# A change to a kernel

A Trainium2 kernel in raw Bass. Each change is traced through the code before it is run; then its result is given, and at the end why.

## The inputs

From the reference program:

~~~python
kernel_name = 'mk_seq_preln_d1_jaxref_r8_6dc7f8'
~~~

The reference program's inputs, by name, type and shape:

~~~text
L0_attn_x: float32 [32, 256, 128]
L0_attn_conv_w: float32 [3, 128]
L0_attn_W_bc: float32 [128, 32]
L0_attn_b_bc: float32 [32]
L0_attn_W_dt: float32 [128, 8]
L0_attn_b_dt: float32 [8]
L0_attn_W_dtp: float32 [8, 128]
L0_attn_b_dtp: float32 [128]
L0_attn_A_log: float32 [128, 16]
L0_attn_Dcoeff: float32 [128]
L0_ffn_ln1_g: float32 [128]
L0_ffn_ln1_b: float32 [128]
L0_ffn_w1: float32 [512, 128]
L0_ffn_b1: float32 [512]
L0_ffn_ln2_g: float32 [512]
L0_ffn_ln2_b: float32 [512]
L0_ffn_w2: float32 [128, 512]
L0_ffn_b2: float32 [128]
~~~

## The kernel

This version passes the check below. Parts that the changes do not touch are left out, as marked.

~~~python
from contextlib import ExitStack
import concourse.bass as bass
import concourse.mybir as mybir
F32 = mybir.dt.float32
BF16 = mybir.dt.bfloat16
ALU = mybir.AluOpType
ACT = mybir.ActivationFunctionType
AX = mybir.AxisListType
P = 128
SEQ = 256
NSTATE = 16
DSUB = P // NSTATE
CHUNK = 512
NB = CHUNK // SEQ
TT = CHUNK // P
QUAD = 4
BLOCKS = P // DSUB
PAIRS = BLOCKS // 2
ROUNDS_I = BLOCKS // QUAD
HID = 512
HC = HID // P
PARTS = 3
DRIVE_BANKS = 3
DECAYS = 8
DECAY_SLOTS = tuple(
    {0: (2, 3), 1: (4, 5), 2: (6, 7), 11: (), 12: (), 13: (), 14: (), 15: (16, 17)}.get(k, (k + 5,))
    for k in range(BLOCKS))
EPS = 1e-5
SETUP_FIRST, SETUP_DVE = 7, 22
HIDDEN_BANK = (2, 0, 1, 2)
RINT = 1.5 * 2.0 ** 23
COLS = {}
_at = 0
for _name, _n in (("conv", 3), ("bB", 1), ("bC", 1), ("bdtp", 1), ("D", 1), ("g1", 1), ("lb1", 1),
                  ("b1", HC), ("g2", HC), ("lb2", HC), ("Alog", BLOCKS),
                  ("wB", P), ("wC", P), ("w1T", HID), ("w2T", HID)):
    COLS[_name] = (_at, _n)
    _at += _n
NCOLS = _at
def drive_bank(k):
    return k % DRIVE_BANKS if k < BLOCKS - 1 else 1
def drive_before(k):
    for back in range(1, BLOCKS + 1):
        if drive_bank((k - back) % BLOCKS) == drive_bank(k):
            return back
class Item:
    def __init__(self, base, i=None):
        self.base, self.i = base, i
    def __add__(self, n):
        return Item(self.base + n, self.i)
    def times(self, per, plus):
        v = per * self.base + plus
        return v if self.i is None else self.i * (2 * per) + v
    def halves(self, per, plus):
        v = per * (self.base // 2) + plus
        return v if self.i is None else self.i * per + v
def wait(eng, sem, value):
    if isinstance(value, int) and value <= 0:
        return
    eng.wait_ge(sem, value)
def preln_ssm_ffn(nc, x, cols, dt_rows, b2_row, out, n_chunks):
    ctx = ExitStack()
    def sb(name, shape, dt=F32):
        return ctx.enter_context(nc.sbuf_tensor(name, shape, dt))
    def pb(name):
        return ctx.enter_context(nc.psum_tensor(name, [P, CHUNK], F32))
    def sem(name):
        return ctx.enter_context(nc.semaphore(name))
    with ctx:
        consts = sb("consts", [P, NCOLS])
        dtw = sb("dtw", [8, 2 * P + 1])
        b2r = sb("b2r", [1, P])
        ident = sb("ident", [P, P])
        ones = sb("ones", [P, P])
# ... lines 75 to 77 left out
        spread = sb("spread", [P, ROUNDS_I, P], BF16)
        gather = sb("gather", [P, ROUNDS_I, 32])
# ... lines 80 to 82 left out
        w_pre = sb("w_pre", [P, P])
        b_pre = sb("b_pre", [P, 1])
        wq = sb("wq", [P, 2, HID])
        wsum = sb("wsum", [P, 2])
        wscale = sb("wscale", [P, 4])
# ... lines 88 to 92 left out
        def col(name):
            a, n = COLS[name]
            return consts[:, a:a + n]
# ... lines 96 to 102 left out
        zT = sb("zT", [P, 2, NB, SEQ + 2])
# ... lines 104 to 113 left out
        decay = sb("decay", [P, DECAYS, CHUNK])
# ... lines 115 to 130 left out
        wtmp = hid[:, 0:2, :]
        lb2m = hid_sq[:, 0].rearrange("p (c n) -> p c n", c=HC)
        dt_ps = pb("dt_ps")
        driven = [pb(f"driven{n}") for n in range(DRIVE_BANKS)]
        y_ps = pb("y_ps")
        side = [pb("side0"), pb("side1"), pb("side2")]
        s_consts = sem("consts_loaded")
        s_pool = sem("pool_setup")
        s_dve = sem("dve_setup")
        s_pe = sem("pe_setup")
        s_act = sem("act_setup")
        s_xf = [sem("xf_loaded0"), sem("xf_loaded1")]
        s_xb = sem("xb_loaded")
# ... lines 144 to 164 left out
        LAST = n_chunks - 1
        def chunk(view, item):
            if item.i is None:
                return view[item.base]
            return view[bass.ds(item.times(1, 0), 1)].rearrange("c p n d -> p (c n) d")
        def live(s, stage):
            return s.i is not None or 0 <= s.base + stage <= LAST
        FRONT, COEF, SCAN, BACK, FFN, TAIL = 2, 1, 0, -1, -2, -3
        LOOP_START = 1 - TAIL
        def steps(setup_rest, step, eng):
            for s in range(-FRONT, 0):
                step(Item(s))
            setup_rest()
            for s in range(0, LOOP_START):
                step(Item(s))
            rounds = (n_chunks - FRONT - LOOP_START) // 2
            with eng.Fori(0, rounds) as i:
                for par in (0, 1):
                    step(Item(LOOP_START + par, i))
            for s in range(LOOP_START + 2 * rounds, n_chunks - TAIL):
                step(Item(s))
        block = ctx.enter_context(nc.Block())
        @block.sync
        def _(sp):
            for q in (0, 1):
                sp.sem_inc(s_out[q], 16)
            def load_front(h):
                q = h.base % 2
                wait(sp, s_z, h.times(1, -1))
                sp.dma_start(xf[:, q], chunk(x_v, h)).then_inc(s_xf[q], 16)
            sp.dma_start(consts[:, :], cols).then_inc(s_consts, 16)
            sp.dma_start(dtw[:, :], dt_rows).then_inc(s_consts, 16)
            sp.dma_start(b2r[:, :], b2_row).then_inc(s_consts, 16)
            def store(h):
                wait(sp, s_res, h.times(1, 1))
                sp.dma_start(chunk(out_v, h), ob[:, h.base % 2]).then_inc(s_out[h.base % 2], 16)
            def step(s):
                h = s + COEF
                qh = h.base % 2
                def stack_part(part, ready):
                    wait(sp, ready, h.times(1, 1))
                    for j in range(QUAD):
                        sp.dma_start(stacked[32 * part:32 * part + 32, qh, j],
                                     parts[32 * j:32 * j + 32, part]).then_inc(s_stack[qh], 16)
                if live(s, FRONT):
                    load_front(s + FRONT)
                if live(s, COEF):
                    wait(sp, s_ips, h.times(BLOCKS, -BLOCKS))
                    stack_part(0, s_hi)
                if live(s, SCAN):
                    wait(sp, s_x2, s.times(1, 0))
                    sp.dma_start(xb[:, :, :], chunk(x_v, s)).then_inc(s_xb, 16)
                if live(s, TAIL - 1):
                    store(s + (TAIL - 1))
                if live(s, COEF):
                    stack_part(1, s_mid)
                    stack_part(2, s_lo)
            steps(lambda: None, step, sp)
            store(Item(LAST))
            for q in (0, 1):
                sp.wait_ge(s_out[q], 16 + 16 * (n_chunks // 2))
        @block.gpsimd
        def _(pool):
            g = nc.gpsimd
# ... lines 229 to 233 left out
            g.memset(pick_sum[:, :, :], 0.0)
            g.memset(avg[:, :], 1.0 / HID).then_inc(s_pool, 1)
            pool.wait_ge(s_pool, 1)
            for n in range(2):
                g.memset(pick_sum[:, n, 16 * n:16 * n + 16], 1.0)
            g.affine_select(out=ident[:, :], in_=ident[:, :], compare_op=ALU.not_equal, fill=1.0,
                            base=0, pattern=[[-1, P]], channel_multiplier=1).then_inc(s_pool, 1)
            v = spread[0:96, :, :].rearrange("p i (n c) -> p i n c", c=DSUB)
            for part in range(PARTS):
                g.affine_select(out=v, in_=v, compare_op=ALU.not_equal, fill=1.0, base=-32 * part,
                                pattern=[[-DSUB, ROUNDS_I], [0, NSTATE], [-1, DSUB]],
                                channel_multiplier=1).then_inc(s_pool, 1)
                pool.wait_ge(s_pool, 3 + part)
            flat = gather[:, :, :].rearrange("p i d -> p (i d)")
            for n in range(NSTATE):
                for i in range(ROUNDS_I):
                    a = 32 * i + DSUB * i
                    w = flat[:, a:a + DSUB]
                    last = g.affine_select(out=w, in_=w, compare_op=ALU.not_equal, fill=1.0,
                                           base=-DSUB * n, pattern=[[-1, DSUB]], channel_multiplier=1)
                last.then_inc(s_pool, 1)
                pool.wait_ge(s_pool, 3 + PARTS + n)
            def step(s):
                q = s.base % 2
                h_n, h_c, h_b, h_t = s + FRONT, s + COEF, s + BACK, s + TAIL
                qt = h_t.base % 2
                def rstd_norm():
                    wait(pool, s_fstat, h_n.times(5, 5))
                    wait(pool, s_z, h_n.times(1, 0))
                    g.tensor_tensor(rstd_f[:, :], mom_f[:, 6], minus_half[:, :], ALU.pow).then_inc(s_frstd, 1)
                def rstd_back():
                    wait(pool, s_bstat, h_b.times(5, 5))
                    wait(pool, s_zz, h_b.times(1, 0))
                    g.tensor_tensor(rstd_b[:, :], mom_b[:, 6], minus_half[:, :], ALU.pow).then_inc(s_brstd, 1)
                def rstd_tail():
                    wait(pool, s_tstat, h_t.times(4, 4))
                    wait(pool, s_res, h_t.times(1, 0))
                    g.tensor_tensor(rstd_t[:, :], mom_t[:, 4], minus_half[:, :], ALU.pow).then_inc(s_trstd, 1)
                def low_part():
                    wait(pool, s_rest, h_c.times(1, 1))
                    wait(pool, s_mid, h_c.times(1, 1))
                    g.tensor_tensor(parts[:, 2], rest[:, :, :], parts[:, 1], ALU.subtract).then_inc(s_lo, 1)
                def residual_const():
                    wait(pool, s_res, h_t.times(1, 0))
                    wait(pool, s_x2, h_t.times(1, 1))
                    g.tensor_tensor(x2c[:, :, :], x2[:, qt],
                                    const_row[:, :].unsqueeze(1).broadcast_to([P, TT, P]),
                                    ALU.add).then_inc(s_x2c, 1)
                if live(s, FRONT):
                    rstd_norm()
                for pair in range(PAIRS):
                    if live(s, SCAN):
                        wait(pool, s_state, s.times(BLOCKS, 2 * pair + 2))
                        if pair % 2 == 0:
                            wait(pool, s_sum, s.times(ROUNDS_I, pair // 2 + 1 - 4))
                        if pair == 0:
                            wait(pool, s_c, s.times(1, 1))
                        g.tensor_tensor(
                            gated[:, pair // 2, 2 * (pair % 2):2 * (pair % 2) + 2, :],
                            state[:, pair % 4, :, :],
                            C_rep[:, q, :].unsqueeze(1).broadcast_to([P, 2, CHUNK]),
                            ALU.mult).then_inc(s_gated, 1)
                    if pair == 1 and live(s, TAIL):
                        residual_const()
                    if pair == 3 and live(s, COEF):
                        low_part()
                    if pair == 3 and live(s, BACK):
                        rstd_back()
                    if pair == 5 and live(s, TAIL):
                        rstd_tail()
            steps(lambda: pool.wait_ge(s_dve, SETUP_DVE), step, pool)
        @block.scalar
        def _(act):
            a = nc.scalar
            EXP_LN = "natural_log_exp_and_others"
            act.preload_act_table_set(EXP_LN)
            act.wait_ge(s_consts, 48)
            a.activation(neg_a[:, :], col("Alog"), ACT.Exp).then_inc(s_act, 1)
            act.wait_ge(s_act, 1)
            a.activation(neg_a[:, :], neg_a[:, :], ACT.Copy, scale=-1.0).then_inc(s_act, 1)
            act.wait_ge(s_act, 2)
            def step(s):
                q = s.base % 2
# ... lines 317 to 319 left out
                def exp_block(m, k):
                    wait(act, s_dps, m.times(BLOCKS, k + 1))
                    wait(act, s_state, m.times(BLOCKS, k + 1 - DECAYS))
                    starts = lambda v: v.rearrange("p (b t) -> p b t", b=NB)[:, :, 1:]
                    a.activation(starts(decay[:, k % DECAYS]), starts(dt_ps[:, :]), ACT.Exp,
                                 scale=neg_a[:, k:k + 1]).then_inc(s_decay, 1)
                def pre_parts():
                    wait(act, s_preps, h_f.times(1, 1))
                    wait(act, s_dt, h_f.times(1, 0))
                    a.activation(relu_pre[:, :], side[0][:, :], ACT.Relu, bias=b_pre[:, 0:1])
                    a.activation(soft_pre[:, :], side[0][:, :], ACT.Abs, bias=b_pre[:, 0:1]).then_inc(s_abs, 1)
                def pre_exp():
                    wait(act, s_abs, h_c.times(1, 1))
                    a.activation(soft_pre[:, :], soft_pre[:, :], ACT.Exp, scale=-1.0).then_inc(s_exp, 1)
                def pre_ln():
                    wait(act, s_exp, h_c.times(1, 1))
                    a.activation(ln_pre[:, :], soft_pre[:, :], ACT.Ln, bias=1.0).then_inc(s_ln, 1)
                def copy_B():
                    wait(act, s_bps, h_c.times(1, 1))
                    wait(act, s_driven, h_c.times(BLOCKS, -BLOCKS))
                    a.activation(B_rep[:, qc], side[1][:, :], ACT.Identity, bias=col("bB")).then_inc(s_b, 1)
                def copy_C():
                    wait(act, s_cps, h_c.times(1, 1))
                    wait(act, s_gated, h_c.times(PAIRS, -PAIRS))
                    a.activation(C_rep[:, qc], side[2][:, :], ACT.Identity, bias=col("bC")).then_inc(s_c, 1)
                def hi_part():
                    wait(act, s_dtx, h_c.times(1, 1))
                    if h_c.i is not None or h_c.base > 0:
                        wait(act, s_stack[1 - qc], (h_c + -1).halves(16 * 12, 16 * 12))
                    a.copy(parts[:, 0], drive_in[:, :, :]).then_inc(s_hi, 1)
                def mid_part():
                    wait(act, s_rest, h_c.times(1, 1))
                    a.copy(parts[:, 1], rest[:, :, :]).then_inc(s_mid, 1)
                def copy_y():
                    wait(act, s_sum, h_b.times(ROUNDS_I, ROUNDS_I))
                    wait(act, s_ytps, h_b.times(1, 0))
                    a.copy(y_sb[:, :], y_ps[:, :]).then_inc(s_y, 1)
                def copy_zT():
                    wait(act, s_ztps, h_f.times(1, 1))
                    wait(act, s_skip, h_f.times(1, -1))
                    wait(act, s_dtx, h_f.times(1, -1))
                    a.copy(zT[:, qf, :, 1:SEQ + 1],
                           side[1][:, :].rearrange("p (b t) -> p b t", b=NB)).then_inc(s_zt, 1)
                def copy_zzT():
                    wait(act, s_zztps, h_h.times(1, 1))
                    wait(act, s_h1, h_h.times(HC, 0))
                    a.copy(zzT[:, :], side[1][:, :]).then_inc(s_zzt, 1)
                def silu():
                    wait(act, s_conv, h_f.times(1, 1))
                    wait(act, s_cps, h_f.times(1, 0))
                    a.activation(u[:, :], side[1][:, :], ACT.Silu).then_inc(s_u, 1)
                def gelu(c):
                    wait(act, s_h1, h_h.times(HC, c + 1))
                    if c == 0:
                        wait(act, s_sums, h_h.times(1, 0))
                    a.activation(hid[:, c], side[HIDDEN_BANK[c]][:, :], ACT.Gelu,
                                 bias=bias1[:, c:c + 1]).then_inc(s_gelu, 1)
                def square(n):
                    wait(act, s_gelu, h_t.times(HC, 2 * n + 2))
                    a.activation(hid_sq[:, 2 * n:2 * n + 2], hid[:, 2 * n:2 * n + 2],
                                 ACT.Square).then_inc(s_sq, 1)
                def copy_ffnT():
                    wait(act, s_h2, h_t.times(1, 1))
                    wait(act, s_otps, h_t.times(1, 0))
                    a.copy(ffnT[:, :], side[0][:, :]).then_inc(s_h2c, 1)
                def copy_sums():
                    wait(act, s_sums, h_t.times(1, 1))
                    wait(act, s_means, h_t.times(1, 0))
                    a.copy(sums[:, :], side[1][:, :]).then_inc(s_sumsc, 1)
                for k in range(BLOCKS):
                    exps = [(s + b // BLOCKS, b % BLOCKS) for b in DECAY_SLOTS[k]
                            if live(s, b // BLOCKS)]
                    if exps:
                        exp_block(*exps[0])
                    if k == 0 and live(s, COEF):
                        pre_exp()
                    if k == 1 and live(s, FFN):
# ... lines 397 to 423 left out
                        if live(s, FFN):
                            for c in range(HC):
                                gelu(c)
                        act.preload_act_table_set(EXP_LN)
                    if k == 15 and live(s, FRONT):
                        pre_parts()
            def rest_of_setup():
                act.wait_ge(s_dve, SETUP_DVE)
            act.wait_ge(s_dve, SETUP_FIRST)
            steps(rest_of_setup, step, act)
        @block.vector
        def _(dve):
            v = nc.vector
            done = [0]
            def link(ins):
                done[0] += 1
                ins.then_inc(s_dve, 1)
                dve.wait_ge(s_dve, done[0])
            v.memset(decay[:, :, :], 0.0)
            link(v.memset(zT[:, :, :, :], 0.0))
            dve.wait_ge(s_consts, 48)
            dve.wait_ge(s_pool, 2)
            for n in range(3):
                link(v.tensor_scalar(diag_conv[:, n], ident[:, :], col("conv")[:, n:n + 1], None, ALU.mult))
            link(v.tensor_scalar(diag_D[:, :], ident[:, :], col("D"), None, ALU.mult))
            dve.wait_ge(s_pe, 1)
            link(v.tensor_copy(w_pre[:, :], y_ps[:, 0:P]))
            link(v.tensor_tensor(b_pre[:, :], y_ps[:, P:P + 1], col("bdtp"), ALU.add))
            assert done[0] == SETUP_FIRST
            def rest_of_setup():
                w_raw = consts[:, COLS["w1T"][0]:COLS["w1T"][0] + 2 * HID].rearrange("p (a n) -> p a n", a=2)
                link(v.scalar_tensor_tensor(wtmp, w_raw, -1.0, w_raw, ALU.mult, ALU.max))
                link(v.reduce_sum(wsum[:, :], wtmp, AX.X))
                dve.wait_ge(s_pe, 2)
                link(v.tensor_scalar(wscale[:, 0:2], y_ps[:, 0:2], 1.0 / (HID * P), 1e-5, ALU.mult, ALU.max))
                link(v.reciprocal(wscale[:, 2:4], wscale[:, 0:2]))
                link(v.reciprocal(wscale[:, 0:2], wscale[:, 2:4]))
                for m in range(2):
                    last = v.tensor_scalar(wtmp[:, m], w_raw[:, m], wscale[:, 2 + m:3 + m], 1.0, ALU.mult, ALU.min)
                link(last)
                link(v.tensor_scalar(wq[:, :, :], wtmp, -1.0, RINT, ALU.max, ALU.add))
                link(v.tensor_scalar(wtmp, wq[:, :, :], RINT, None, ALU.subtract))
                for m in range(2):
                    last = v.scalar_tensor_tensor(wq[:, m], wtmp[:, m], wscale[:, m:m + 1], w_raw[:, m],
                                                  ALU.mult, ALU.subtract)
                link(last)
                link(v.tensor_tensor(wq[:, :, :], wq[:, :, :], w_raw, ALU.add))
                link(v.tensor_scalar(w1g[:, :], wq[:, 0], col("g1"), None, ALU.mult))
                for c in range(HC):
                    v.tensor_scalar(w2g[:, c], wq[:, 1, c * P:(c + 1) * P], col("g2")[:, c:c + 1], None, ALU.mult)
                    last = v.tensor_scalar(lb2m[:, c], ones[:, :], col("lb2")[:, c:c + 1], None, ALU.mult)
                link(last)
                dve.wait_ge(s_pe, 3)
                link(v.tensor_tensor(bias1[:, :], y_ps[:, 4:4 + HC], col("b1"), ALU.add))
                link(v.tensor_copy(const_row[:, :], y_ps[:, 2 * P:3 * P]))
                for c in range(HC):
                    last = v.tensor_tensor(w2c[:, c], w2g[:, c], y_ps[:, P:2 * P], ALU.subtract)
                link(last)
                assert done[0] == SETUP_DVE, done
            def step(s):
                q = s.base % 2
                h_n, h_c, h_b, h_t = s + FRONT, s + COEF, s + BACK, s + TAIL
                qn, qc, qb, qt = (h.base % 2 for h in (h_n, h_c, h_b, h_t))
                def drive_block(m, k):
                    wait(dve, s_ips, m.times(BLOCKS, k + 1))
                    if k == 0:
                        wait(dve, s_b, m.times(1, 1))
                    v.tensor_tensor(driven[drive_bank(k)][:, :], driven[drive_bank(k)][:, :], B_rep[:, m.base % 2],
                                    ALU.mult).then_inc(s_driven, 1)
                def scan_block(k):
                    wait(dve, s_decay, s.times(BLOCKS, k + 1))
                    wait(dve, s_driven, s.times(BLOCKS, k + 1))
                    if k % 2 == 0:
                        wait(dve, s_gated, s.times(PAIRS, k // 2 + 1 - 4))
                    v.tensor_tensor_scan(state[:, (k // 2) % 4, k % 2], decay[:, k % DECAYS],
                                         driven[drive_bank(k)][:, :], 0.0, ALU.mult, ALU.add).then_inc(s_state, 1)
                def moments(stats, m, done, h, scale, plus, per=5):
                    wait(dve, done, h.times(per, 1))
                    v.tensor_tensor(m[:, 0], stats[:, :, 1], stats[:, :, 4], ALU.add)
                    v.tensor_tensor(m[:, 1], stats[:, :, 1], stats[:, :, 4], ALU.subtract)
                    v.tensor_tensor(m[:, 2], stats[:, :, 2], stats[:, :, 5], ALU.add).then_inc(done, 1)
                    wait(dve, done, h.times(per, 2))
                    v.tensor_scalar(m[:, 4], m[:, 0], 0.5, None, ALU.mult)
                    v.scalar_tensor_tensor(m[:, 3], m[:, 1], 0.25, m[:, 1], ALU.mult, ALU.mult).then_inc(done, 1)
                    wait(dve, done, h.times(per, 3))
                    v.scalar_tensor_tensor(m[:, 5], m[:, 2], 1.0 / P, m[:, 3], ALU.mult, ALU.add).then_inc(done, 1)
                    wait(dve, done, h.times(per, 4))
                    v.tensor_scalar(m[:, 6], m[:, 5], scale, plus, ALU.mult, ALU.add).then_inc(done, 1)
                def norm_stats():
                    wait(dve, s_xf[qn], h_n.halves(16, 16))
                    for n in range(TT):
                        last = v.bn_stats(stats_f[:, n], xf[:, qn, n])
                    last.then_inc(s_fstat, 1)
                    moments(stats_f, mom_f, s_fstat, h_n, 1.0, EPS)
                def norm_z():
                    wait(dve, s_frstd, h_n.times(1, 1))
                    wait(dve, s_ztps, h_n.times(1, 0))
                    for n in range(TT):
                        last = v.tensor_scalar(z[:, n], xf[:, qn, n], mom_f[:, 4, n:n + 1], rstd_f[:, n:n + 1],
                                               ALU.subtract, ALU.mult)
                    last.then_inc(s_z, 1)
                def dt_parts():
                    wait(dve, s_ln, h_c.times(1, 1))
                    wait(dve, s_zt, h_c.times(1, 1))
                    v.tensor_tensor(drive_in[:, 0], relu_pre[:, :], ln_pre[:, :], ALU.add).then_inc(s_dt, 1)
                    wait(dve, s_dt, h_c.times(1, 1))
                    v.tensor_tensor(drive_in[:, 1].rearrange("p (b t) -> p b t", b=NB),
                                    drive_in[:, 0].rearrange("p (b t) -> p b t", b=NB),
                                    zT[:, qc, :, 1:SEQ + 1], ALU.mult).then_inc(s_dtx, 1)
                def residue():
                    wait(dve, s_hi, h_c.times(1, 1))
                    wait(dve, s_lo, h_c.times(1, 0))
                    v.tensor_tensor(rest[:, :, :], drive_in[:, :, :], parts[:, 0], ALU.subtract).then_inc(s_rest, 1)
                def back_residual():
# ... lines 538 to 544 left out
                    for n in range(TT):
                        last = v.bn_stats(stats_b[:, n], x2[:, qb, n])
                    last.then_inc(s_bstat, 1)
                    moments(stats_b, mom_b, s_bstat, h_b, 1.0 + EPS, EPS * EPS)
                def back_zz():
                    wait(dve, s_brstd, h_b.times(1, 1))
                    wait(dve, s_zztps, h_b.times(1, 0))
                    for n in range(TT):
                        last = v.tensor_scalar(zz[:, n], x2[:, qb, n], mom_b[:, 4, n:n + 1], rstd_b[:, n:n + 1],
                                               ALU.subtract, ALU.mult)
                    last.then_inc(s_zz, 1)
                def tail_stats():
                    groups = side[0][:, :].rearrange("p (n c w r) -> p w n c r", n=TT, c=HC, w=2)[:, :, :, :, 0]
# ... lines 558 to 560 left out
                    v.scalar_tensor_tensor(mom_t[:, 2], mom_t[:, 0], 1.0 / HID ** 2, mom_t[:, 0],
                                           ALU.mult, ALU.mult).then_inc(s_tstat, 1)
                    wait(dve, s_tstat, h_t.times(4, 2))
                    v.scalar_tensor_tensor(mom_t[:, 3], mom_t[:, 1], 1.0 / HID, mom_t[:, 2],
                                           ALU.mult, ALU.subtract).then_inc(s_tstat, 1)
                    wait(dve, s_tstat, h_t.times(4, 3))
                    v.tensor_scalar(mom_t[:, 4], mom_t[:, 3], 0.0, EPS, ALU.max, ALU.add).then_inc(s_tstat, 1)
                def tail_result():
                    wait(dve, s_x2c, h_t.times(1, 1))
                    wait(dve, s_out[qt], h_t.halves(16, 16))
                    wait(dve, s_otps, h_t.times(1, 1))
                    wait(dve, s_trstd, h_t.times(1, 1))
                    for n in range(TT):
                        last = v.scalar_tensor_tensor(ob[:, qt, n], side[2][:, n * P:(n + 1) * P],
                                                      rstd_t[:, n:n + 1], x2c[:, n], ALU.mult, ALU.add)
                    last.then_inc(s_res, 1)
                if s.i is None and s.base == 0:
                    drive_block(s, 0)
                for k in range(BLOCKS):
                    if live(s, SCAN):
                        if k < BLOCKS - 1:
                            drive_block(s, k + 1)
                        scan_block(k)
                    if k == BLOCKS - 1 and live(s, SCAN) and live(s + 1, SCAN):
                        drive_block(s + 1, 0)
                    if k == 0 and live(s, FRONT):
                        norm_stats()
                    if k == 1 and live(s, COEF):
                        dt_parts()
                    if k == 4 and live(s, FRONT):
                        norm_z()
                    if k == 5 and live(s, COEF):
                        residue()
                    if k == 7 and live(s, BACK):
                        back_residual()
                    if k == 9 and live(s, TAIL):
                        tail_stats()
                    if k == 13 and live(s, BACK):
                        back_zz()
                    if k == 15 and live(s, TAIL):
                        tail_result()
            steps(rest_of_setup, step, dve)
        @block.tensor
        def _(pe):
            mm = nc.tensor.matmul
            pe.wait_ge(s_consts, 48)
            mm(y_ps[:, 0:P], dtw[:, 0:P], dtw[:, P:2 * P], start=True, stop=True)
            mm(y_ps[:, P:P + 1], dtw[:, P:2 * P], dtw[:, 2 * P:2 * P + 1], start=True, stop=True).then_inc(s_pe, 1)
            pe.wait_ge(s_pool, 2 + PARTS + NSTATE)
            pe.wait_ge(s_dve, SETUP_FIRST)
            def rest_of_setup():
                pe.wait_ge(s_dve, SETUP_FIRST + 2)
                mm(y_ps[:, 0:2], ones[:, :], wsum[:, :], start=True, stop=True).then_inc(s_pe, 1)
                pe.wait_ge(s_dve, SETUP_DVE - 3)
                for c in range(HC):
                    mm(y_ps[:, 4 + c:5 + c], wq[:, 0, c * P:(c + 1) * P], col("lb1"), start=True, stop=True)
                for c in range(HC):
                    mm(y_ps[:, P:2 * P], avg[:, :], w2g[:, c], start=(c == 0), stop=(c == HC - 1))
                for c in range(HC):
                    mm(y_ps[:, 2 * P:3 * P], lb2m[:, c], wq[:, 1, c * P:(c + 1) * P], start=(c == 0), stop=False)
                mm(y_ps[:, 2 * P:3 * P], ones[0:1, :], b2r[:, :], start=False, stop=True).then_inc(s_pe, 1)
                pe.wait_ge(s_dve, SETUP_DVE)
            def step(s):
                q = s.base % 2
                h_f, h_c, h_b = s + FRONT, s + COEF, s + BACK
                h_h, h_t = s + FFN, s + TAIL
                def spread_dt(m, k):
                    if k == 0:
                        wait(pe, s_stack[m.base % 2], m.halves(16 * 12, 16 * 12))
                    wait(pe, s_decay, m.times(BLOCKS, k))
                    mm(dt_ps[:, :], spread[0:96, k // QUAD], stacked[0:96, m.base % 2, k % QUAD, 0],
                       start=True, stop=True).then_inc(s_dps, 1)
                def spread_dtx(k):
                    wait(pe, s_state, s.times(BLOCKS, k + 1 - drive_before(k)))
                    mm(driven[drive_bank(k)][:, :], spread[0:96, k // QUAD], stacked[0:96, q, k % QUAD, 1],
                       start=True, stop=True).then_inc(s_ips, 1)
                def sum_quad(m, i):
                    wait(pe, s_gated, m.times(PAIRS, 2 * i + 2))
                    for j in range(QUAD):
                        last = mm(y_ps[32 * j:32 * j + 32, :], gather[:, i], gated[:, i, j],
                                  start=False, stop=(i == ROUNDS_I - 1), skip_group_check=True)
                    last.then_inc(s_sum, 1)
                def skip_term():
                    wait(pe, s_y, s.times(1, 0))
                    mm(y_ps[:, :].rearrange("p (b t) -> p b t", b=NB), diag_D[:, :], zT[:, q, :, 1:SEQ + 1],
                       start=True, stop=False, skip_group_check=True).then_inc(s_skip, 1)
                def bank_read(*readers):
                    for stage, read, per, count in readers:
                        if live(s, stage):
                            wait(pe, read, (s + stage).times(per, count))
                            return
                def transposes(to, source, done):
                    for n in range(TT):
                        last = nc.tensor.transpose(side[to][:, n * P:(n + 1) * P], source(n), ident[:, :])
                    last.then_inc(done, 1)
                def convolve(n):
                    if n == 0:
                        wait(pe, s_zt, h_f.times(1, 1))
                    ins = mm(side[1][:, :].rearrange("p (b t) -> p b t", b=NB), diag_conv[:, n],
                             zT[:, h_f.base % 2, :, n:n + SEQ], start=(n == 0), stop=(n == 2))
                    if n == 2:
                        ins.then_inc(s_conv, 1)
                def first(c):
                    if c == 0:
                        wait(pe, s_zzt, h_h.times(1, 1))
                        bank_read((BACK, s_x2, 1, 1),
                                  (COEF, s_c, 1, 1),
# ... lines 668 to 679 left out
                def pre():
                    wait(pe, s_u, h_f.times(1, 1))
                    bank_read((FFN, s_gelu, HC, 2),
                              (FRONT - 1, s_abs, 1, 1))
                    mm(side[0][:, :], w_pre[:, :], u[:, :], start=True, stop=True).then_inc(s_preps, 1)
                def fill_B():
                    wait(pe, s_u, h_c.times(1, 1))
                    bank_read((BACK - 1, s_zzt, 1, 1))
                    mm(side[1][:, :], col("wB"), u[:, :], start=True, stop=True).then_inc(s_bps, 1)
                def fill_C():
                    bank_read((TAIL - 1, s_res, 1, 1),
                              (FFN - 1, s_gelu, HC, HC),
                              (BACK - 1, s_x2, 1, 1),
                              (COEF - 1, s_c, 1, 1))
                    mm(side[2][:, :], col("wC"), u[:, :], start=True, stop=True).then_inc(s_cps, 1)
                def second(c):
                    if c == 0:
                        wait(pe, s_gelu, h_t.times(HC, HC))
                        bank_read((FRONT - 1, s_abs, 1, 1))
                    ins = mm(side[0][:, :], w2c[:, c], hid[:, c], start=(c == 0), stop=(c == HC - 1))
                    if c == HC - 1:
                        ins.then_inc(s_h2, 1)
                def hidden_sums(n):
                    if n == 0:
                        bank_read((COEF, s_b, 1, 1),
                                  (BACK - 1, s_zzt, 1, 1))
                    else:
                        wait(pe, s_sq, h_t.times(2, 2))
                    for c in range(HC):
                        last = mm(side[1][32 * c:32 * c + 32, :], pick_sum[:, n], (hid, hid_sq)[n][:, c],
                                  start=(n == 0), stop=(n == 1), skip_group_check=True)
                    if n == 1:
                        last.then_inc(s_sums, 1)
                def transpose_y():
                    wait(pe, s_y, h_b.times(1, 1))
                    bank_read((COEF, s_c, 1, 1),
                              (TAIL - 1, s_res, 1, 1))
                    transposes(2, lambda n: y_sb[:, n * P:(n + 1) * P], s_ytps)
                def transpose_sums():
                    wait(pe, s_sumsc, h_t.times(1, 1))
                    wait(pe, s_h2c, h_t.times(1, 1))
                    transposes(0, lambda n: sums[:, n * P:(n + 1) * P], s_means)
                def transpose_z():
                    wait(pe, s_z, h_f.times(1, 1))
                    bank_read((TAIL, s_sumsc, 1, 1),
                              (COEF, s_b, 1, 1))
                    transposes(1, lambda n: z[:, n], s_ztps)
                def transpose_zz():
                    wait(pe, s_zz, h_b.times(1, 1))
                    bank_read((FFN, s_gelu, HC, 3),
                              (FRONT, s_u, 1, 1),
                              (TAIL, s_sumsc, 1, 1),
                              (COEF, s_b, 1, 1))
                    transposes(1, lambda n: zz[:, n], s_zztps)
                def transpose_ffn():
                    wait(pe, s_h2c, h_t.times(1, 1))
                    bank_read((FFN, s_gelu, HC, HC),
                              (BACK, s_x2, 1, 1),
                              (TAIL - 1, s_res, 1, 1))
                    transposes(2, lambda n: ffnT[:, n * P:(n + 1) * P], s_otps)
                for k in range(BLOCKS):
                    second_dt = [b for b in DECAY_SLOTS[k][1:] if live(s, b // BLOCKS)]
                    next_dt = [b + BLOCKS * ((k + 1) // BLOCKS) for b in DECAY_SLOTS[(k + 1) % BLOCKS][:1]]
                    next_dt = [b for b in next_dt if live(s, b // BLOCKS)]
                    if live(s, SCAN):
                        spread_dtx(k)
                    if k in (0, 1, 2, 3) and live(s, TAIL):
                        second(k)
                    if k == 6 and live(s, SCAN):
                        skip_term()
                    if k == 12 and live(s, FFN):
# ... lines 751 to 783 left out
                    if k == 15 and live(s, BACK):
                        transpose_zz()
                    if k == 15 and live(s, TAIL):
                        transpose_ffn()
                    for b in next_dt:
                        spread_dt(s + b // BLOCKS, b % BLOCKS)
            steps(rest_of_setup, step, pe)
def kernel(**inputs):
    import numpy as np
    import concourse.bacc as bacc
    from concourse.bass_utils import run_bass_kernel_spmd
    a = {k: np.asarray(v) for k, v in inputs.items()}
    f = lambda name: a["L0_" + name]
    xs = f("attn_x")
    tokens = xs.shape[0] * xs.shape[1]
    a_log = f("attn_A_log").reshape(QUAD, ROUNDS_I, DSUB, NSTATE).transpose(3, 2, 1, 0).reshape(P, BLOCKS)
    w_bc, b_bc = f("attn_W_bc"), f("attn_b_bc")
    packed = {
        "conv": f("attn_conv_w").T,
        "bB": np.repeat(b_bc[:NSTATE], DSUB)[:, None], "bC": np.repeat(b_bc[NSTATE:], DSUB)[:, None],
        "bdtp": f("attn_b_dtp")[:, None], "D": f("attn_Dcoeff")[:, None],
        "g1": f("ffn_ln1_g")[:, None], "lb1": f("ffn_ln1_b")[:, None],
        "b1": f("ffn_b1").reshape(HC, P).T, "g2": f("ffn_ln2_g").reshape(HC, P).T,
        "lb2": f("ffn_ln2_b").reshape(HC, P).T, "Alog": a_log,
        "wB": np.repeat(w_bc[:, :NSTATE], DSUB, axis=1), "wC": np.repeat(w_bc[:, NSTATE:], DSUB, axis=1),
        "w1T": f("ffn_w1").T,
        "w2T": f("ffn_w2").T.reshape(HC, P, P).transpose(1, 0, 2).reshape(P, HID),
    }
    arrays = {
        "x": np.ascontiguousarray(xs.reshape(tokens, P)),
        "cols": np.ascontiguousarray(np.concatenate([packed[k] for k in COLS], axis=1)),
        "dt_rows": np.ascontiguousarray(np.concatenate(
            [f("attn_W_dt").T, f("attn_W_dtp"), f("attn_b_dt")[:, None]], axis=1)),
        "b2_row": np.ascontiguousarray(f("ffn_b2")[None, :]),
    }
    nc = bacc.Bacc("TRN2", target_bir_lowering=False, num_devices=1)
    aps = [nc.dram_tensor(k, v.shape, mybir.dt.from_np(v.dtype), kind="ExternalInput").ap()
           for k, v in arrays.items()]
    out = nc.dram_tensor("out", (tokens, P), F32, kind="ExternalOutput").ap()
    preln_ssm_ffn(nc, *aps, out, tokens // CHUNK)
    r = run_bass_kernel_spmd(nc, [arrays], core_ids=[0])
    return r.results[0]["out"].reshape(xs.shape)
~~~

## The check

Each version is built for the chip and then run in the instruction-level simulator with its race detector on. The run must end, and the outputs must be finite and agree with the reference within bounds. A version can fail by a data race, a semaphore race, a deadlock, NaN or inf, wrong values, a read of memory that it has not written, or a refusal by the build. The simulator fills memory that was never written with NaN and refuses most reads of bytes that still belong to an earlier tile.

## Change 1, to the kernel above

~~~diff
--- before.py
+++ after.py
@@ -26,7 +26,7 @@
     {0: (2, 3), 1: (4, 5), 2: (6, 7), 11: (), 12: (), 13: (), 14: (), 15: (16, 17)}.get(k, (k + 5,))
     for k in range(BLOCKS))
 EPS = 1e-5
-SETUP_FIRST, SETUP_DVE = 7, 22
+SETUP_DIAG, SETUP_PRE, SETUP_SUMS, SETUP_GAINS, SETUP_ALL = 5, 7, 9, 19, 22
 HIDDEN_BANK = (2, 0, 1, 2)
 RINT = 1.5 * 2.0 ** 23
 COLS = {}
@@ -37,6 +37,7 @@
     COLS[_name] = (_at, _n)
     _at += _n
 NCOLS = _at
+FIRST_COLS = COLS["w1T"][0]
 def drive_bank(k):
     return k % DRIVE_BANKS if k < BLOCKS - 1 else 1
 def drive_before(k):
@@ -134,7 +135,7 @@
         driven = [pb(f"driven{n}") for n in range(DRIVE_BANKS)]
         y_ps = pb("y_ps")
         side = [pb("side0"), pb("side1"), pb("side2")]
-        s_consts = sem("consts_loaded")
+        s_consts, s_weights = sem("consts_loaded"), sem("weights_loaded")
         s_pool = sem("pool_setup")
         s_dve = sem("dve_setup")
         s_pe = sem("pe_setup")
@@ -171,10 +172,11 @@
             return s.i is not None or 0 <= s.base + stage <= LAST
         FRONT, COEF, SCAN, BACK, FFN, TAIL = 2, 1, 0, -1, -2, -3
         LOOP_START = 1 - TAIL
-        def steps(setup_rest, step, eng):
+        def at_start(s, n):
+            return s.i is None and s.base == n
+        def steps(step, eng):
             for s in range(-FRONT, 0):
                 step(Item(s))
-            setup_rest()
             for s in range(0, LOOP_START):
                 step(Item(s))
             rounds = (n_chunks - FRONT - LOOP_START) // 2
@@ -192,9 +194,11 @@
                 q = h.base % 2
                 wait(sp, s_z, h.times(1, -1))
                 sp.dma_start(xf[:, q], chunk(x_v, h)).then_inc(s_xf[q], 16)
-            sp.dma_start(consts[:, :], cols).then_inc(s_consts, 16)
+            sp.dma_start(consts[:, 0:FIRST_COLS], cols[:, 0:FIRST_COLS]).then_inc(s_consts, 16)
+            load_front(Item(0))
             sp.dma_start(dtw[:, :], dt_rows).then_inc(s_consts, 16)
-            sp.dma_start(b2r[:, :], b2_row).then_inc(s_consts, 16)
+            sp.dma_start(consts[:, FIRST_COLS:], cols[:, FIRST_COLS:]).then_inc(s_weights, 16)
+            sp.dma_start(b2r[:, :], b2_row).then_inc(s_weights, 16)
             def store(h):
                 wait(sp, s_res, h.times(1, 1))
                 sp.dma_start(chunk(out_v, h), ob[:, h.base % 2]).then_inc(s_out[h.base % 2], 16)
@@ -206,7 +210,7 @@
                     for j in range(QUAD):
                         sp.dma_start(stacked[32 * part:32 * part + 32, qh, j],
                                      parts[32 * j:32 * j + 32, part]).then_inc(s_stack[qh], 16)
-                if live(s, FRONT):
+                if live(s, FRONT) and not at_start(s, -FRONT):
                     load_front(s + FRONT)
                 if live(s, COEF):
                     wait(sp, s_ips, h.times(BLOCKS, -BLOCKS))
@@ -219,7 +223,7 @@
                 if live(s, COEF):
                     stack_part(1, s_mid)
                     stack_part(2, s_lo)
-            steps(lambda: None, step, sp)
+            steps(step, sp)
             store(Item(LAST))
             for q in (0, 1):
                 sp.wait_ge(s_out[q], 16 + 16 * (n_chunks // 2))
@@ -238,21 +242,22 @@
                 g.memset(pick_sum[:, n, 16 * n:16 * n + 16], 1.0)
             g.affine_select(out=ident[:, :], in_=ident[:, :], compare_op=ALU.not_equal, fill=1.0,
                             base=0, pattern=[[-1, P]], channel_multiplier=1).then_inc(s_pool, 1)
-            v = spread[0:96, :, :].rearrange("p i (n c) -> p i n c", c=DSUB)
-            for part in range(PARTS):
-                g.affine_select(out=v, in_=v, compare_op=ALU.not_equal, fill=1.0, base=-32 * part,
-                                pattern=[[-DSUB, ROUNDS_I], [0, NSTATE], [-1, DSUB]],
-                                channel_multiplier=1).then_inc(s_pool, 1)
-                pool.wait_ge(s_pool, 3 + part)
-            flat = gather[:, :, :].rearrange("p i d -> p (i d)")
-            for n in range(NSTATE):
-                for i in range(ROUNDS_I):
-                    a = 32 * i + DSUB * i
-                    w = flat[:, a:a + DSUB]
-                    last = g.affine_select(out=w, in_=w, compare_op=ALU.not_equal, fill=1.0,
-                                           base=-DSUB * n, pattern=[[-1, DSUB]], channel_multiplier=1)
-                last.then_inc(s_pool, 1)
-                pool.wait_ge(s_pool, 3 + PARTS + n)
+            def block_matrices():
+                v = spread[0:96, :, :].rearrange("p i (n c) -> p i n c", c=DSUB)
+                for part in range(PARTS):
+                    g.affine_select(out=v, in_=v, compare_op=ALU.not_equal, fill=1.0, base=-32 * part,
+                                    pattern=[[-DSUB, ROUNDS_I], [0, NSTATE], [-1, DSUB]],
+                                    channel_multiplier=1).then_inc(s_pool, 1)
+                    pool.wait_ge(s_pool, 3 + part)
+                flat = gather[:, :, :].rearrange("p i d -> p (i d)")
+                for n in range(NSTATE):
+                    for i in range(ROUNDS_I):
+                        a = 32 * i + DSUB * i
+                        w = flat[:, a:a + DSUB]
+                        last = g.affine_select(out=w, in_=w, compare_op=ALU.not_equal, fill=1.0,
+                                               base=-DSUB * n, pattern=[[-1, DSUB]], channel_multiplier=1)
+                    last.then_inc(s_pool, 1)
+                    pool.wait_ge(s_pool, 3 + PARTS + n)
             def step(s):
                 q = s.base % 2
                 h_n, h_c, h_b, h_t = s + FRONT, s + COEF, s + BACK, s + TAIL
@@ -281,6 +286,10 @@
                                     ALU.add).then_inc(s_x2c, 1)
                 if live(s, FRONT):
                     rstd_norm()
+                if at_start(s, -FRONT):
+                    block_matrices()
+                if at_start(s, 0):
+                    pool.wait_ge(s_dve, SETUP_ALL)
                 for pair in range(PAIRS):
                     if live(s, SCAN):
                         wait(pool, s_state, s.times(BLOCKS, 2 * pair + 2))
@@ -301,13 +310,13 @@
                         rstd_back()
                     if pair == 5 and live(s, TAIL):
                         rstd_tail()
-            steps(lambda: pool.wait_ge(s_dve, SETUP_DVE), step, pool)
+            steps(step, pool)
         @block.scalar
         def _(act):
             a = nc.scalar
             EXP_LN = "natural_log_exp_and_others"
             act.preload_act_table_set(EXP_LN)
-            act.wait_ge(s_consts, 48)
+            act.wait_ge(s_consts, 32)
             a.activation(neg_a[:, :], col("Alog"), ACT.Exp).then_inc(s_act, 1)
             act.wait_ge(s_act, 1)
             a.activation(neg_a[:, :], neg_a[:, :], ACT.Copy, scale=-1.0).then_inc(s_act, 1)
@@ -387,6 +396,12 @@
                     wait(act, s_means, h_t.times(1, 0))
                     a.copy(sums[:, :], side[1][:, :]).then_inc(s_sumsc, 1)
                 for k in range(BLOCKS):
+                    if k == 4 and at_start(s, -FRONT):
+                        act.wait_ge(s_dve, SETUP_DIAG)
+                    if k == 12 and at_start(s, -FRONT):
+                        act.wait_ge(s_dve, SETUP_PRE)
+                    if k == 0 and at_start(s, 0):
+                        act.wait_ge(s_dve, SETUP_ALL)
                     exps = [(s + b // BLOCKS, b % BLOCKS) for b in DECAY_SLOTS[k]
                             if live(s, b // BLOCKS)]
                     if exps:
@@ -427,10 +442,7 @@
                         act.preload_act_table_set(EXP_LN)
                     if k == 15 and live(s, FRONT):
                         pre_parts()
-            def rest_of_setup():
-                act.wait_ge(s_dve, SETUP_DVE)
-            act.wait_ge(s_dve, SETUP_FIRST)
-            steps(rest_of_setup, step, act)
+            steps(step, act)
         @block.vector
         def _(dve):
             v = nc.vector
@@ -439,23 +451,28 @@
                 done[0] += 1
                 ins.then_inc(s_dve, 1)
                 dve.wait_ge(s_dve, done[0])
-            v.memset(decay[:, :, :], 0.0)
-            link(v.memset(zT[:, :, :, :], 0.0))
-            dve.wait_ge(s_consts, 48)
+            v.memset(decay[:, :, :].rearrange("p n (b t) -> p n b t", b=NB)[:, :, :, 0], 0.0)
+            v.memset(zT[:, :, :, 0], 0.0)
+            link(v.memset(zT[:, :, :, SEQ + 1], 0.0))
+            dve.wait_ge(s_consts, 32)
             dve.wait_ge(s_pool, 2)
             for n in range(3):
                 link(v.tensor_scalar(diag_conv[:, n], ident[:, :], col("conv")[:, n:n + 1], None, ALU.mult))
             link(v.tensor_scalar(diag_D[:, :], ident[:, :], col("D"), None, ALU.mult))
-            dve.wait_ge(s_pe, 1)
-            link(v.tensor_copy(w_pre[:, :], y_ps[:, 0:P]))
-            link(v.tensor_tensor(b_pre[:, :], y_ps[:, P:P + 1], col("bdtp"), ALU.add))
-            assert done[0] == SETUP_FIRST
-            def rest_of_setup():
-                w_raw = consts[:, COLS["w1T"][0]:COLS["w1T"][0] + 2 * HID].rearrange("p (a n) -> p a n", a=2)
+            assert done[0] == SETUP_DIAG
+            w_raw = consts[:, COLS["w1T"][0]:COLS["w1T"][0] + 2 * HID].rearrange("p (a n) -> p a n", a=2)
+            def weight_sums():
+                dve.wait_ge(s_pe, 1)
+                link(v.tensor_copy(w_pre[:, :], y_ps[:, 0:P]))
+                link(v.tensor_tensor(b_pre[:, :], y_ps[:, P:P + 1], col("bdtp"), ALU.add))
+                assert done[0] == SETUP_PRE
+                dve.wait_ge(s_weights, 32)
                 link(v.scalar_tensor_tensor(wtmp, w_raw, -1.0, w_raw, ALU.mult, ALU.max))
                 link(v.reduce_sum(wsum[:, :], wtmp, AX.X))
+                assert done[0] == SETUP_SUMS
+            def quantise():
                 dve.wait_ge(s_pe, 2)
-                link(v.tensor_scalar(wscale[:, 0:2], y_ps[:, 0:2], 1.0 / (HID * P), 1e-5, ALU.mult, ALU.max))
+                link(v.tensor_scalar(wscale[:, 0:2], y_ps[:, 3 * P:3 * P + 2], 1.0 / (HID * P), 1e-5, ALU.mult, ALU.max))
                 link(v.reciprocal(wscale[:, 2:4], wscale[:, 0:2]))
                 link(v.reciprocal(wscale[:, 0:2], wscale[:, 2:4]))
                 for m in range(2):
@@ -473,13 +490,15 @@
                     v.tensor_scalar(w2g[:, c], wq[:, 1, c * P:(c + 1) * P], col("g2")[:, c:c + 1], None, ALU.mult)
                     last = v.tensor_scalar(lb2m[:, c], ones[:, :], col("lb2")[:, c:c + 1], None, ALU.mult)
                 link(last)
+                assert done[0] == SETUP_GAINS
+            def finish_constants():
                 dve.wait_ge(s_pe, 3)
                 link(v.tensor_tensor(bias1[:, :], y_ps[:, 4:4 + HC], col("b1"), ALU.add))
                 link(v.tensor_copy(const_row[:, :], y_ps[:, 2 * P:3 * P]))
                 for c in range(HC):
                     last = v.tensor_tensor(w2c[:, c], w2g[:, c], y_ps[:, P:2 * P], ALU.subtract)
                 link(last)
-                assert done[0] == SETUP_DVE, done
+                assert done[0] == SETUP_ALL
             def step(s):
                 q = s.base % 2
                 h_n, h_c, h_b, h_t = s + FRONT, s + COEF, s + BACK, s + TAIL
@@ -585,6 +604,12 @@
                         drive_block(s + 1, 0)
                     if k == 0 and live(s, FRONT):
                         norm_stats()
+                    if k == 1 and at_start(s, -FRONT):
+                        weight_sums()
+                    if k == 5 and at_start(s, -FRONT):
+                        quantise()
+                    if k == 6 and at_start(s, 1 - FRONT):
+                        finish_constants()
                     if k == 1 and live(s, COEF):
                         dt_parts()
                     if k == 4 and live(s, FRONT):
@@ -599,19 +624,20 @@
                         back_zz()
                     if k == 15 and live(s, TAIL):
                         tail_result()
-            steps(rest_of_setup, step, dve)
+            steps(step, dve)
         @block.tensor
         def _(pe):
             mm = nc.tensor.matmul
-            pe.wait_ge(s_consts, 48)
+            pe.wait_ge(s_consts, 32)
             mm(y_ps[:, 0:P], dtw[:, 0:P], dtw[:, P:2 * P], start=True, stop=True)
             mm(y_ps[:, P:P + 1], dtw[:, P:2 * P], dtw[:, 2 * P:2 * P + 1], start=True, stop=True).then_inc(s_pe, 1)
-            pe.wait_ge(s_pool, 2 + PARTS + NSTATE)
-            pe.wait_ge(s_dve, SETUP_FIRST)
-            def rest_of_setup():
-                pe.wait_ge(s_dve, SETUP_FIRST + 2)
-                mm(y_ps[:, 0:2], ones[:, :], wsum[:, :], start=True, stop=True).then_inc(s_pe, 1)
-                pe.wait_ge(s_dve, SETUP_DVE - 3)
+            pe.wait_ge(s_pool, 2)
+            pe.wait_ge(s_dve, SETUP_DIAG)
+            def weight_totals():
+                pe.wait_ge(s_dve, SETUP_SUMS)
+                mm(y_ps[:, 3 * P:3 * P + 2], ones[:, :], wsum[:, :], start=True, stop=True).then_inc(s_pe, 1)
+            def constant_products():
+                pe.wait_ge(s_dve, SETUP_GAINS)
                 for c in range(HC):
                     mm(y_ps[:, 4 + c:5 + c], wq[:, 0, c * P:(c + 1) * P], col("lb1"), start=True, stop=True)
                 for c in range(HC):
@@ -619,7 +645,6 @@
                 for c in range(HC):
                     mm(y_ps[:, 2 * P:3 * P], lb2m[:, c], wq[:, 1, c * P:(c + 1) * P], start=(c == 0), stop=False)
                 mm(y_ps[:, 2 * P:3 * P], ones[0:1, :], b2r[:, :], start=False, stop=True).then_inc(s_pe, 1)
-                pe.wait_ge(s_dve, SETUP_DVE)
             def step(s):
                 q = s.base % 2
                 h_f, h_c, h_b = s + FRONT, s + COEF, s + BACK
@@ -741,6 +766,16 @@
                     second_dt = [b for b in DECAY_SLOTS[k][1:] if live(s, b // BLOCKS)]
                     next_dt = [b + BLOCKS * ((k + 1) // BLOCKS) for b in DECAY_SLOTS[(k + 1) % BLOCKS][:1]]
                     next_dt = [b for b in next_dt if live(s, b // BLOCKS)]
+                    if k == 7 and at_start(s, -FRONT):
+                        weight_totals()
+                    if k == 12 and at_start(s, -FRONT):
+                        pe.wait_ge(s_dve, SETUP_PRE)
+                    if k == 7 and at_start(s, 1 - FRONT):
+                        constant_products()
+                    if k == 12 and at_start(s, 1 - FRONT):
+                        pe.wait_ge(s_pool, 2 + PARTS + NSTATE)
+                    if k == 0 and at_start(s, 0):
+                        pe.wait_ge(s_dve, SETUP_ALL)
                     if live(s, SCAN):
                         spread_dtx(k)
                     if k in (0, 1, 2, 3) and live(s, TAIL):
@@ -787,7 +822,7 @@
                         transpose_ffn()
                     for b in next_dt:
                         spread_dt(s + b // BLOCKS, b % BLOCKS)
-            steps(rest_of_setup, step, pe)
+            steps(step, pe)
 def kernel(**inputs):
     import numpy as np
     import concourse.bacc as bacc
~~~

### Trace

1. Hunks in order.
- The constants become SETUP_DIAG 5, SETUP_PRE 7, SETUP_SUMS 9, SETUP_GAINS 19, SETUP_ALL 22. FIRST_COLS is new.
- `s_weights` is new, `at_start` is new, and `steps` loses an argument.
- sync: the `consts` load is split in two, `load_front(Item(0))` moves earlier, and `b2r` counts on `s_weights`.
- gpsimd: the `spread`/`gather` selects move into step -2, and a SETUP_ALL wait goes to step 0.
- scalar: `s_consts` 32, and staged `s_dve` waits.
- vector: `decay` and `zT` memsets shrink to edge columns; the setup becomes three functions; `wscale` reads `y_ps[:, 384:386]`.
- tensor: staged waits, and two setup functions inside steps -2 and -1.

2. Do the loads still cover every reader? The widths before w1T are 3+6+12+16+128+128 = 293, so FIRST_COLS = 293 and the two slices meet there. `s_consts` now gets two DMAs, total 32, and all three waiters ask for the total 32, so no partial count satisfies them. Alog, bB, bC, conv, bdtp, lb1, wB and wC lie below 293. w1T and w2T are read through `w_raw`, after `dve.wait_ge(s_weights, 32)`, again the total.

3. Who orders the tensor engine's read of `b2r`? It has no wait on `s_weights`. `constant_products` waits `s_dve` 19, and the vector increments from 8 on come after its wait of 32 on `s_weights`. The chain DMA, vector, tensor holds.

4. Is the first front load issued exactly once? `load_front(Item(0))` has the wait value -1, skipped, and adds 16 to `s_xf[0]`. Step -2 is excluded by `not at_start(s, -FRONT)`. Step -1 loads item 1 into slot 1 with value 0, skipped. Step 0 loads item 2 into slot 0 after `s_z` 1. `norm_stats` asks 16, 16, 32 on the matching semaphores, so the counts agree.

5. Vector counts by hand. One linked memset gives 1, three `diag_conv` give 4, `diag_D` 5. `w_pre` 6, `b_pre` 7; the absolute value 8, `reduce_sum` 9. `quantise`: three `wscale` links 12, clip 13, round 14, subtract 15, the pair 16, add 17, `w1g` 18, gains 19. `finish_constants`: 20, 21, 22. Every assertion holds.

6. Do the shrunken memsets leave bytes unwritten? `decay` viewed as [P, 8, 2, 256] gets t = 0 cleared, a [P,8,2] write. `exp_block` fills `[:, :, 1:]` of the same view, so a scan of slot k % 8 after `s_decay` reads 2 cleared and 510 computed elements. For `zT`, columns 0 and 257 are cleared for both slots and both sequences; `copy_zT` writes 1 to 256. `convolve(0)` reads 0..255 and `convolve(2)` reads 2..257, all written. `dt_parts` and `skip_term` read only 1..256.

7. Are those memsets ordered with other engines? The first two carry no increment; the third, on the same strict-FIFO vector queue that the Trainium skill describes, carries 1 and the engine waits for it. FIFO issue alone is not the closing fact: the skill also says the next vector op does not start until the pipe empties, while warning that this does not make data visible. Here many linked instructions and waits follow before any reader. The tensor engine waits `s_dve` 5 before its steps; `copy_zT` waits `s_ztps`, which follows that. Scalar writes disjoint columns anyway, and it passes `s_dve` 5 at k = 4 of step -2, long before the first exponential.

8. `y_ps` bank, by owner. Tensor writes 0:129, `s_pe` 1. Vector reads it for links 6 and 7. `weight_totals` waits 9, writes 384:386, `s_pe` 2; vector reads it at link 10. `constant_products` waits 19, past that read, and raises `s_pe` 3; `finish_constants` reads for 20 to 22. Tensor waits 22 at step 0, k = 0, before `skip_term` at k = 6 touches the bank. No two engines overlap there. Each start=True clears bits over the bank, not data, as the skill says; the two accumulating groups in `constant_products` run one after the other and finish before another begins, so none loses its sum.

9. Can step -2 stall in a circle? Vector: statistics at k = 0 need the front load; `weight_sums` at k = 1 needs `s_pe` 1 and the weights; `norm_z` at k = 4 needs `s_frstd`, which gpsimd issues before `block_matrices`; `quantise` at k = 5 needs `s_pe` 2. Tensor reaches `weight_totals` at k = 7 and waits there for `s_dve` 9, reached at vector's k = 1. Scalar's waits of 5 and 7 are both met by vector's k = 1. No circle among printed lines; the placements of the front calls in lines 751 to 783 and 397 to 423 are left out.

10. Step -1. Vector needs `s_ln` (scalar, fed by `pre_parts` at k = 15 of step -2), `s_frstd` 2 (gpsimd after `block_matrices`), `s_hi`, then `s_pe` 3 at k = 6. Tensor issues `constant_products` at k = 7 having waited on 19, reached in step -2. Vector produces nothing in step -1 after k = 6, since SCAN, BACK and TAIL are not live. Gpsimd and scalar wait 22 only at step 0.

11. When are `spread` and `gather` first read? `next_dt` gives block 16 at tensor k = 14 of step -1, that is item 0, block 0. In step -2 the same block maps to item -1, not live. The wait `s_pool` 2+3+16 = 21 stands at k = 12 of step -1. The gpsimd increments are ident 2, parts 3 to 5, gather 6 to 21. It closes. `ones`, `ident` and `avg` are covered by `s_pool` 2, with their memsets issued before those increments as far as printed; lines 229 to 233 are left out.

12. `w_pre` and `b_pre`: `pre_parts` sits at scalar k = 15, after its wait of 7 at k = 12. Tensor's `pre` is in an unseen line; its wait of 7 is at k = 12. Even so, `weight_totals` at k = 7 already waited for 9, which is above 7, so `w_pre` is ready from k = 7 onward.

13. Shared scratch: `wtmp` lies in `hid` and `lb2m` in `hid_sq`. `gelu` first runs at step 2, and scalar waited 22 at step 0. `const_row` is read by gpsimd from step 3, also after 22. `bias1`, `w1g` and `w2c` have their first use from step 2 on.

14. Names: all five `steps` calls use the two-argument form; no printed use of SETUP_FIRST or SETUP_DVE remains. `w_raw` is now bound in the vector body before the functions that use it.

15. Weighing: no fault found in the printed lines. The riskiest new access is the tensor engine's `constant_products` inside step -1, reading `b2r` and rewriting `y_ps`; `pe.wait_ge(s_dve, SETUP_GAINS)` closes it. The remaining doubt is where the unseen calls stand. The forecast is that the version passes.

Verdict before the run: it passes the check (chance of passing: 88 in 100).

### Result

The version passed the check.

## Why change 1 passed

A near version failed with a data race:

~~~text
PsumBankConflict: PSUM bank conflict (core 0): DVE READ(y_ps) and the earlier PE WRITE(y_ps) both use PSUM bank 4, partitions 0-31, and nothing orders them: the earlier instruction is PE instruction #3 and engine DVE is only synchronized with PE instructions through #2.
Prior Instruction I-3352 :  PE Matmult wait:S[dve_setup]>=7 out=[dt.float32@y_ps_set+384:[[512, 128], [1, 2]]] in=[dt.float32@wsum_set:[[2, 128], [1, 2]], dt.float32@ones_set:[[128, 128], [1, 128]]] start_tensor_calc=True stop_tensor_calc=True tile_size=(128, 128) tile_position=(0, 0)  update:S[pe_setup]++1
[cut]
~~~

From that version to this one:

~~~diff
--- before.py
+++ after.py
@@ -27,5 +27,5 @@
     for k in range(BLOCKS))
 EPS = 1e-5
-SETUP_DIAG, SETUP_SUMS, SETUP_PRE, SETUP_GAINS, SETUP_ALL = 5, 7, 9, 19, 22
+SETUP_DIAG, SETUP_PRE, SETUP_SUMS, SETUP_GAINS, SETUP_ALL = 5, 7, 9, 19, 22
 HIDDEN_BANK = (2, 0, 1, 2)
 RINT = 1.5 * 2.0 ** 23
@@ -463,4 +463,8 @@
             w_raw = consts[:, COLS["w1T"][0]:COLS["w1T"][0] + 2 * HID].rearrange("p (a n) -> p a n", a=2)
             def weight_sums():
+                dve.wait_ge(s_pe, 1)
+                link(v.tensor_copy(w_pre[:, :], y_ps[:, 0:P]))
+                link(v.tensor_tensor(b_pre[:, :], y_ps[:, P:P + 1], col("bdtp"), ALU.add))
+                assert done[0] == SETUP_PRE
                 dve.wait_ge(s_weights, 32)
                 link(v.scalar_tensor_tensor(wtmp, w_raw, -1.0, w_raw, ALU.mult, ALU.max))
@@ -468,8 +472,4 @@
                 assert done[0] == SETUP_SUMS
             def quantise():
-                dve.wait_ge(s_pe, 1)
-                link(v.tensor_copy(w_pre[:, :], y_ps[:, 0:P]))
-                link(v.tensor_tensor(b_pre[:, :], y_ps[:, P:P + 1], col("bdtp"), ALU.add))
-                assert done[0] == SETUP_PRE
                 dve.wait_ge(s_pe, 2)
                 link(v.tensor_scalar(wscale[:, 0:2], y_ps[:, 3 * P:3 * P + 2], 1.0 / (HID * P), 1e-5, ALU.mult, ALU.max))
~~~

The easiest break is the `y_ps` bank, shared by `w_pre`, `b_pre`, the weight totals and the later constant products. In this version `weight_sums` first waits `s_pe` 1, then links the two reads of `y_ps[:, 0:P]` and `y_ps[:, P:P + 1]` as `s_dve` 6 and 7. The absolute value and the sum follow as 8 and 9. `weight_totals` has `pe.wait_ge(s_dve, SETUP_SUMS)` with 9, so both reads are complete before the matmul writes `y_ps[:, 3 * P:3 * P + 2]`.

The near version put those two reads in `quantise`, and set SETUP_SUMS to 7. Its message shows the matmul I-3352 with `dve_setup>=7`, an output at `y_ps_set+384`, and DVE known to be synchronized with PE only through #2. The DVE read is not printed in full, but it is one of the two moved reads, the `w_pre` copy or the `b_pre` sum: only those follow `s_pe` 1, raised by PE instruction #2, and precede the wait for `s_pe` 2.

Columns 0 to 128 and 384 to 385 are disjoint, yet they lie in one bank. That a shared bank and quadrant suffices comes from the message ("both use PSUM bank 4, partitions 0-31") and agrees with the Trainium skill's PSUM page, which reports a collision error even at disjoint columns. On a chip this pair is not run.

The trace in hindsight. The forecast was right. Step 8 decided it: links 6 and 7 read the bank, `weight_totals` waits 9, and link 10 reads only after `s_pe` 2. Step 5's recount of 5, 7, 9, 19 and 22 supports it. 

Step 15 ranked `constant_products` as the riskiest access, while the near version broke at `weight_totals`; step 8 had closed that place too. Steps 9, 11 and 12 touched left-out lines: the placement of the front calls, the early gpsimd memsets, and the call of `pre`. The simulator pass settles those doubts for this run, and nothing about the chip.

To carry over. When setup work is moved among pipeline steps and several results share one PSUM bank and quadrant, check that a wait of the writer's engine, or a barrier, covers every other engine's earlier read of that bank and quadrant, even a read of other columns.
